# A change to a kernel

A Trainium2 kernel in raw Bass. Each change is traced through the code before it is run; then its result is given, and at the end why.

## The inputs

From the reference program:

~~~python
kernel_name = 'mk_macaron_d2_jaxref_r8_e247c4'
~~~

The reference program's inputs, by name, type and shape:

~~~text
L0_attn_x: float32 [4, 1024, 128]
L0_attn_router_w: float32 [128, 4]
L0_attn_in_w: float32 [4, 128, 772]
L0_attn_conv_w: float32 [4, 512, 4]
L0_attn_conv_b: float32 [4, 512]
L0_attn_dt_bias: float32 [4, 4]
L0_attn_A_log: float32 [4, 4]
L0_attn_D_skip: float32 [4, 4]
L0_attn_norm_w: float32 [4, 256]
L0_attn_out_w: float32 [4, 256, 128]
L0_ffn_w1s: float32 [128, 512]
L0_ffn_w2s: float32 [128, 512]
L0_ffn_w3s: float32 [512, 128]
L0_ffn_W1: float32 [8, 128, 512]
L0_ffn_W2: float32 [8, 128, 512]
L0_ffn_W3: float32 [8, 512, 128]
L0_ffn_Wg: float32 [128, 8]
L1_attn_w_q: float32 [16, 128]
L1_attn_b_q: float32 [16]
L1_attn_w_k: float32 [16, 128]
L1_attn_b_k: float32 [16]
L1_ffn_W1: float32 [8, 128, 512]
L1_ffn_b1: float32 [8, 512]
L1_ffn_W2: float32 [8, 512, 128]
L1_ffn_b2: float32 [8, 128]
L1_ffn_Wg: float32 [128, 8]
L1_ffn_bg: float32 [8]
~~~

## The kernel

This version passes the check below. Parts that the changes do not touch are left out, as marked.

~~~python
import numpy as np
import concourse.bass as bass
from concourse import mybir
from contextlib import ExitStack
F32 = mybir.dt.float32
BF16 = mybir.dt.bfloat16
I32 = mybir.dt.int32
U32 = mybir.dt.uint32
ALU = mybir.AluOpType
ACT = mybir.ActivationFunctionType
AX = mybir.AxisListType
ds = bass.ds
STAGES = ("ffn0", "mamba", "ffn0", "ffn1", "attn", "ffn1")
P = 128
D = 128
BATCH, SEQ = 4, 1024
TOK = BATCH * SEQ
NT = TOK // P
GRP = 4
NG = NT // GRP
# ... lines 21 to 27 left out
MEH = ME * MH
NM = ME + MEH
TAPS = 4
QK = 16
# ... lines 32 to 34 left out
        self.sem = ctx.enter_context(nc.semaphore(name))
# ... lines 36 to 41 left out
class Bench:
# ... lines 43 to 45 left out
    def sb(self, name, shape, dt=F32):
        return self.ctx.enter_context(self.nc.sbuf_tensor(name, shape, dt))
# ... lines 48 to 77 left out
def rounds(eng, n, lag, ring, step, fetch=None):
# ... lines 79 to 81 left out
    for t in range(lag):
        step(fixed(t), lambda behind: fetch(t, 1, behind)[0])
    with eng.Fori(0, full) as i:
        held = {}
        def ahead(q):
            def expert(behind):
                if behind not in held:
                    held[behind] = fetch(i * ring + lag, ring, behind)
# ... lines 90 to 94 left out
    for t in range(lag + full * ring, n + lag):
        step(fixed(t), lambda behind: fetch(t, 1, behind)[0])
def prepare(k, router, nr, loads, keep_rows):
    with ExitStack() as stack:
        back = k.scope(stack)("back", [P, NG, k.pending, GRP, D]) if k.pending else None
        normalised(k, back, router, nr, loads, keep_rows)
def normalised(k, back, router, nr, loads, keep_rows):
    nc = k.nc
    top, x, xn = k.pending, k.x, k.xn
# ... lines 104 to 107 left out
    transposed, xt_copied, routed, logits_kept = (
# ... lines 109 to 111 left out
    xnT, stat, mv, rstd = k.xnT, k.stat, k.mv, k.rstd
    rows = k.xn_rows.rearrange("(p t) d -> p t d", t=NT)
    ps_t, ps_r = k.ps[:, 0:2, :], k.ps[:, 2:4, :]
    k.start()
    with nc.Block() as block:
        @block.vector
        def _(dve):
            V = nc.vector
            def statistics(g):
                r = g % 2
                take_back(k, dve, g, top, back, returned)
                for j in range(GRP):
                    ins = V.bn_stats(stat[:, r, j, :], x[:, (g * GRP + j) * D:(g * GRP + j + 1) * D])
                ins.then_inc(own.sem, 1)
                dve.wait_ge(own.sem, own.at(g + 1))
                for j in range(GRP):
                    ins = V.bn_aggr(mv[:, r, j, :], stat[:, r, j, :])
                ins.then_inc(var_ready.sem, 1)
            def normalise(g):
                r = g % 2
                dve.wait_ge(rstd_ready.sem, rstd_ready.at(g + 1))
                for j in range(GRP):
                    t = g * GRP + j
                    ins = V.tensor_scalar(xn[:, t, :], x[:, t * D:(t + 1) * D],
                                          mv[:, r, j, 0:1], rstd[:, r, j:j + 1], ALU.subtract, ALU.mult)
                ins.then_inc(xn_ready.sem, 1)
            for g in range(NG + 1):
                if g < NG:
                    statistics(g)
# ... lines 141 to 153 left out
        def _(sp):
            bring_back(k, sp, top, back, returned)
            for dst, src in loads:
                sp.dma_start(dst, src, allow_slow_non_contiguous=True).then_inc(weights_in.sem, 16)
            if keep_rows:
                for g in range(NG):
                    sp.wait_ge(xn_ready.sem, xn_ready.at(g + 1))
                    sp.dma_start(rows[:, g * GRP:(g + 1) * GRP, :], xn[:, g * GRP:(g + 1) * GRP, :]).then_inc(stored.sem, 16)
# ... lines 162 to 164 left out
        def _(pe):
            def transpose(g):
                r = g % 2
                pe.wait_ge(xn_ready.sem, xn_ready.at(g + 1))
                pe.wait_ge(xt_copied.sem, xt_copied.at(g - 1))
                for j in range(GRP):
                    ins = nc.tensor.transpose(ps_t[:, r, j * P:(j + 1) * P], xn[:, g * GRP + j, :], k.ident[:, :])
                ins.then_inc(transposed.sem, 1)
            def score(g):
                r = g % 2
                pe.wait_ge(xt_copied.sem, xt_copied.at(g + 1))
                pe.wait_ge(logits_kept.sem, logits_kept.at(g - 1))
                for j in range(GRP):
                    ins = nc.tensor.matmul(ps_r[:, r, j * nr:(j + 1) * nr], xnT[:, (g * GRP + j) * P:(g * GRP + j + 1) * P],
                                           router, start=True, stop=True)
                ins.then_inc(routed.sem, 1)
            for g in range(NG + 1):
                if g < NG:
                    transpose(g)
                if g and nr:
                    score(g - 1)
        @block.scalar
        def _(act):
            def copy(g):
                act.wait_ge(transposed.sem, transposed.at(g + 1))
                nc.scalar.copy(xnT[:, g * GRP * P:(g + 1) * GRP * P], ps_t[:, g % 2, :]).then_inc(xt_copied.sem, 1)
            def keep(g):
                act.wait_ge(routed.sem, routed.at(g + 1))
                nc.scalar.copy(k.logits[:, g * GRP * nr:(g + 1) * GRP * nr], ps_r[:, g % 2, 0:GRP * nr]
                               ).then_inc(logits_kept.sem, 1)
            for g in range(NG + 1):
                if g < NG:
                    copy(g)
# ... lines 198 to 200 left out
    for s in (var_ready, rstd_ready, xn_ready, own, pool_own, transposed, xt_copied):
# ... lines 202 to 211 left out
def bring_back(k, sp, top, back, returned):
# ... lines 213 to 215 left out
    for g in range(NG):
        for c in range(top):
            sp.dma_start(back[:, g, c], kept[:, c, g * GRP:(g + 1) * GRP, :]).then_inc(returned[g].sem, 16)
def take_back(k, dve, g, top, back, returned):
# ... lines 220 to 223 left out
    if top == 1:
        xg = k.x[:, g * GRP * D:(g + 1) * GRP * D]
        V.scalar_tensor_tensor(xg, back[:, g, 0].rearrange("p j d -> p (j d)"), 0.5, xg,
# ... lines 227 to 229 left out
    for c in range(top):
        for j in range(GRP):
            t = g * GRP + j
            xt = k.x[:, t * D:(t + 1) * D]
            ins = V.scalar_tensor_tensor(xt, back[:, g, c, j, :], k.gate[:, c, t:t + 1], xt, ALU.mult, ALU.add)
# ... lines 235 to 269 left out
def route_positions(k, do, top):
    V, r4 = k.nc.vector, k.by_expert[4]
    NP = top * NT
    for c in range(top):
        cols = slice(c * NT, (c + 1) * NT)
        do(V.tensor_tensor(r4, k.by_expert[c], k.rt[3][:, :].rearrange("p (e t) -> p t e", e=NE), ALU.mult))
        do(V.tensor_reduce(k.posf[:, cols], r4, AX.X, ALU.add))
# ... lines 277 to 290 left out
def route(k, slots):
# ... lines 292 to 299 left out
    ps_rank, ps_cnt = k.ps[:, 0, 0:NE * NT], k.ps[:, 1, 0:NE * NT]
# ... lines 301 to 355 left out
def match_vector(k, dve, n, slots):
    V, r = k.nc.vector, n % 2
    cols = slice(n * GRP, (n + 1) * GRP)
    dve.wait_ge(k.lanes_put.sem, k.lanes_put.at(n - 1))
    dve.wait_ge(k.tiles_put.sem, k.tiles_put.at(n - 1))
    V.tensor_tensor(k.match[:, r, :, 0:slots], bcast(k.iota_bf[:, 0:slots], 1, GRP), bcast(k.hi[:, cols], 2, slots),
                    ALU.is_equal).then_inc(k.matched.sem, 1)
    dve.wait_ge(k.placed.sem, k.placed.at(n - 1))
    V.tensor_tensor(k.oh_lane[:, r, :, :], bcast(k.iota_bf[:, 0:P], 1, GRP), bcast(k.lo[:, cols], 2, P),
# ... lines 365 to 378 left out
def place_end(k, dve, batches, slots, top):
    V, table, own = k.nc.vector, k.ps[:, 6, 0:2 * slots], k.place_own
# ... lines 381 to 396 left out
def open_table(k, slots):
    k.nc.tensor.matmul(k.ps[:, 6, 0:2 * slots], k.ones_bf[:, :], k.zeros_bf[:, 0:2 * slots], start=True,
                       stop=False, skip_group_check=True)
def place_tensor(k, pe, n, slots):
# ... lines 401 to 403 left out
    for j in range(GRP):
        ins = k.nc.tensor.matmul(k.ps[:, 6, 0:2 * slots], k.oh_lane[:, n % 2, j, :], k.oh_slot[:, n % 2, j, 0:2 * slots],
                                 start=False, stop=False, skip_group_check=True)
    ins.then_inc(k.placed.sem, 1)
def shared(k, shared_loads, expert_loads, slots, early):
# ... lines 409 to 414 left out
    transposed, xt_copied, routed, logits_kept = (
# ... lines 416 to 421 left out
    h1, h2, py = k.ps[:, 0:2, :], k.ps[:, 2:4, :], k.ps[:, 4:6, :]
    ps_s, ps_t = k.ps[:, 6, 0:GRP * NE], k.ps[:, 7, :]
    ps_rank, ps_cnt = k.ps[:, 7, 0:NE * NT], k.ps[:, 7, NE * NT:2 * NE * NT]
    L3 = k.logits[:, 0:NT * NE].rearrange("p (t e) -> p t e", e=NE)
    stat, mv, rstd, x, xn, xnT = k.stat, k.mv, k.rstd, k.x, k.xn, k.xnT
    rows = k.xn_rows.rearrange("(p t) d -> p t d", t=NT)
# ... lines 428 to 432 left out
    with nc.Block() as block:
        @block.vector
        def _(dve):
            V = nc.vector
            do = Chain(dve, route_own)
            def statistics(g):
                r = g % 2
                for j in range(GRP):
                    ins = V.bn_stats(stat[:, r, j, :], x[:, (g * GRP + j) * D:(g * GRP + j + 1) * D])
                ins.then_inc(own.sem, 1)
                dve.wait_ge(own.sem, own.at(g + 1))
                for j in range(GRP):
                    ins = V.bn_aggr(mv[:, r, j, :], stat[:, r, j, :])
                ins.then_inc(var_ready.sem, 1)
            def normalise(g):
                r = g % 2
                dve.wait_ge(rstd_ready.sem, rstd_ready.at(g + 1))
                for j in range(GRP):
                    t = g * GRP + j
                    ins = V.tensor_scalar(xn[:, t, :], x[:, t * D:(t + 1) * D],
                                          mv[:, r, j, 0:1], rstd[:, r, j:j + 1], ALU.subtract, ALU.mult)
                ins.then_inc(xn_ready.sem, 1)
            def inner(u):
                g, b = divmod(u, FB)
# ... lines 457 to 461 left out
            def add(g):
                dve.wait_ge(down_done.sem, down_done.at(g + 1))
                xg = x[:, g * GRP * D:(g + 1) * GRP * D]
                V.scalar_tensor_tensor(xg, py[:, g % 2, :], 0.5, xg, ALU.mult, ALU.add).then_inc(added.sem, 1)
            statistics(0)
            statistics(1)
            normalise(0)
            for g in range(2, 5):
                statistics(g)
                normalise(g - 1)
            for u in range(NU):
# ... lines 473 to 475 left out
                if u in (1, 3):
                    statistics(u // 2 + 6)
                if u == 6:
                    normalise(7)
                if u == 0:
                    statistics(5)
# ... lines 482 to 523 left out
        def _(sp):
# ... lines 525 to 528 left out
            for g in range(NG):
                sp.wait_ge(xn_ready.sem, xn_ready.at(g + 1))
                sp.dma_start(rows[:, g * GRP:(g + 1) * GRP, :], xn[:, g * GRP:(g + 1) * GRP, :]).then_inc(stored.sem, 16)
# ... lines 532 to 534 left out
        def _(pe):
            def turn(g):
                pe.wait_ge(xn_ready.sem, xn_ready.at(g + 1))
                pe.wait_ge(xt_copied.sem, xt_copied.at(g))
                for j in range(GRP):
                    ins = nc.tensor.transpose(ps_t[:, j * P:(j + 1) * P], xn[:, g * GRP + j, :], k.ident[:, :])
                ins.then_inc(transposed.sem, 1)
            def score(g):
                pe.wait_ge(xt_copied.sem, xt_copied.at(g + 1))
                pe.wait_ge(logits_kept.sem, logits_kept.at(g))
                for j in range(GRP):
                    ins = nc.tensor.matmul(ps_s[:, j * NE:(j + 1) * NE], xnT[:, (g * GRP + j) * P:(g * GRP + j + 1) * P],
                                           k.wg0[:, :], start=True, stop=True)
                ins.then_inc(routed.sem, 1)
            def up_block(u):
                g, b = divmod(u, FB)
                if u == 0:
                    pe.wait_ge(shared_in.sem, shared_in.at(len(shared_loads)))
                if b == 0:
                    pe.wait_ge(xt_copied.sem, xt_copied.at(g + 1))
                pe.wait_ge(ready.sem, ready.at(u - 1))
                tokens = xnT[:, g * GRP * P:(g + 1) * GRP * P]
# ... lines 557 to 569 left out
            for u in range(NU):
# ... lines 571 to 573 left out
                if u in SCORE:
                    score(SCORE[u])
# ... lines 576 to 586 left out
        def _(act):
            def copy(g):
                act.wait_ge(transposed.sem, transposed.at(g + 1))
                nc.scalar.copy(xnT[:, g * GRP * P:(g + 1) * GRP * P], ps_t).then_inc(xt_copied.sem, 1)
            def keep(g):
                act.wait_ge(routed.sem, routed.at(g + 1))
                nc.scalar.copy(k.logits[:, g * GRP * NE:(g + 1) * GRP * NE], ps_s).then_inc(logits_kept.sem, 1)
            nc.scalar.activation(k.spare[:, 1:2], k.zero[:, 0:1], ACT.Gelu)
            copy(0)
            for u in range(NU):
# ... lines 597 to 599 left out
                if u in TURN:
                    copy(TURN[u])
# ... lines 602 to 607 left out
    for s in (var_ready, rstd_ready, xn_ready, own, pool_own, transposed, xt_copied, routed, logits_kept, stored):
# ... lines 609 to 617 left out
def experts(k, top, slots, early=0, by_token=False):
# ... lines 619 to 626 left out
    ps_t, py = k.ps[:, 0:2, 0:P], k.ps[:, 6:8, 0:D]
    h1, h2 = (k.ps[:, 2:4, :], k.ps[:, 4:6, :]) if top == 1 else (k.ps[:, 2:6, :], None)
# ... lines 629 to 633 left out
    def reader(engine):
        def fetch(t, count, behind):
            shift = behind % 4
            _, held = nc.values_load_multi_w_load_instructions(
                k.slot_expert[0:1, shift, ds(t - behind + shift, count)], engines=(engine,), min_val=0, max_val=NE - 1,
                skip_runtime_bounds_check_because="the table counts the experts whose first slot lies before a slot")
            return held
        return fetch
    k.start()
    with nc.Block() as block:
# ... lines 644 to 670 left out
        def _(pe):
            def turn(s, q, n):
                pe.wait_ge(gathered[q].sem, gathered[q].at(n + 1))
                pe.wait_ge(gT_ready.sem, gT_ready.at(s - 1))
                nc.tensor.transpose(ps_t[:, q % 2, :], k.rows_in[:, q, :], k.ident[:, :]).then_inc(transposed.sem, 1)
# ... lines 676 to 692 left out
            def down(s, q, n, e):
                pe.wait_ge(inner_ready.sem, inner_ready.at(s + 1))
                pe.wait_ge(y_ready.sem, y_ready.at(s - 1))
                for b in range(FB):
                    ins = nc.tensor.matmul(py[:, q % 2, :], k.inner_slot[:, q % RING, b * P:(b + 1) * P],
                                           w_dn[:, ds(e * (FB * D) + b * D, D)], start=(b == 0), stop=(b == FB - 1))
# ... lines 699 to 708 left out
        def _(act):
            def weights(s, q, n, e):
                act.wait_ge(up_done.sem, up_done.at(s - 1))
                nc.scalar.copy(k.w_slot[:, q % 2, :], w_up[:, ds(e * wide, wide)]).then_inc(weights_ready.sem, 1)
            def rows(s, q, n):
                act.wait_ge(transposed.sem, transposed.at(s + 1))
                act.wait_ge(up_done.sem, up_done.at(s - 1))
                nc.scalar.copy(k.gT[:, q % 2, :], ps_t[:, q % 2, :]).then_inc(gT_ready.sem, 1)
# ... lines 717 to 727 left out
            def step(at, expert):
                if at(0) and top == 2:
                    weights(*at(0), expert(0))
                if at(0):
                    rows(*at(0))
# ... lines 733 to 739 left out
        def _(dve):
# ... lines 741 to 749 left out
            def bias(s, q, n, e):
# ... lines 751 to 767 left out
            def output_biased(s, q, n, e):
# ... lines 769 to 771 left out
                V.tensor_tensor(k.y[:, q, :], py[:, q % 2, :], k.b2[:, ds(e * D, D)], ALU.add
                                ).then_inc(y_ready.sem, 1)
            def step(at, expert):
# ... lines 775 to 780 left out
                        output(*at(4))
                else:
                    if at(1):
                        bias(*at(1), expert(1))
                    if at(2):
                        silu(*at(2), expert(2))
                    if at(4):
                        output_biased(*at(4), expert(4))
            rounds(dve, slots, LEADS, RING, step, reader(mybir.EngineType.DVE))
    for s in (transposed, gT_ready, up_done, act_done, inner_ready, down_done, y_ready):
        s.close(slots)
    weights_ready.close(slots)
    if top == 2:
        biased.close(slots)
    for q in range(AHEAD):
        gathered[q].close((slots - q + AHEAD - 1) // AHEAD)
    for q in range(RING):
        stored[q].close((slots - q + RING - 1) // RING)
    k.pending = top
def attend(k, w):
# ... lines 801 to 807 stand in the diff
    w_turned, w_ready = k.counter("attn_w_turned"), k.counter("attn_w_ready")
    masks, zeros = k.counter("attn_masks"), k.counter("attn_zeros")
    projected, qk_ready = k.counter("attn_projected"), k.counter("attn_qk_ready")
    scored, summed, maxed, expd, turned, pt_ready, mixed, added = (
        k.counter(f"attn_{n}") for n in ("scored", "sum_inverted", "max_ready", "exp_done", "probs_turned",
                                        "probsT_ready", "mixed", "added"))
    own = k.counter("attn_vector_step")
    weights_in, bias_in = k.counter("weights_in", 16), k.counter("attn_bias_in", 16)
    stat_own, pool_own = k.counter("prep_vector_step"), k.counter("prep_pool_step")
    var_ready, rstd_ready, xn_ready, transposed, xt_copied = (
        k.counter(n) for n in ("prep_var_ready", "prep_rstd_ready", "prep_xn_ready", "prep_transposed", "prep_xt_copied"))
    back_counters(k)
    returned = [k.counter(f"attn_fetched{g}", 16, lead=0) for g in range(NG)]
    assert k.pending == 2
    k.pending = 0
    with ExitStack() as stack:
        S = k.scope(stack)
        back = S("back", [P, NG, 2, GRP, D])
        wqk, wT, bqk = S("wqk", [QK, 2, D]), S("wT", [P, 2, HALF]), S("bqk", [P, 2])
        qT, kT = S("qT", [P, TOK]), S("kT", [P, TOK])
        probs, pT = S("probs", [P, KEPT, SEQ]), S("pT", [P, 2, SEQ])
        keep, fill = S("keep", [P, P]), S("fill", [P, P])
        top, nmax, total, inv = S("top", [P, 2]), S("nmax", [P, 2]), S("total", [P, 8]), S("inv", [P, 2])
        shift = S("shift", [P, 2, GRP])
        x, xn, xnT, stat, mv, rstd = k.x, k.xn, k.xnT, k.stat, k.mv, k.rstd
        loads = [(wqk[:, 0, :], w["L1_attn_w_q"]), (wqk[:, 1, :], w["L1_attn_w_k"])]
# ... lines 834 to 851 stand in the diff
        k.start()
        with nc.Block() as block:
            @block.sync
            def _(sp):
                wait(sp, weights_in, len(loads))
                wait(sp, bias_in, len(biases))
            @block.gpsimd
            def _(pool):
                G = nc.gpsimd
                def deviations(g):
                    r = g % 2
                    wait(pool, var_ready, g + 1)
                    wait(pool, xn_ready, g - 1)
                    G.tensor_tensor(rstd[:, r, :], mv[:, r, :, 1], k.eps[:, 0:GRP], ALU.add).then_inc(pool_own.sem, 1)
                    wait(pool, pool_own, g * 3 + 1)
                    G.tensor_tensor(rstd[:, r, :], rstd[:, r, :], k.minus_half[:, 0:GRP], ALU.pow).then_inc(pool_own.sem, 1)
                    wait(pool, pool_own, g * 3 + 2)
                    G.tensor_tensor(shift[:, r, :], rstd[:, r, :], mv[:, r, :, 0], ALU.mult).then_inc(pool_own.sem, 1)
                    wait(pool, pool_own, g * 3 + 3)
                    G.tensor_scalar(shift[:, r, :], shift[:, r, :], -1.0, None, ALU.mult).then_inc(rstd_ready.sem, 1)
                def fetch(g, c):
                    for t in range(g * GRP, (g + 1) * GRP):
                        G.indirect_dma_start(back[:, g, c, t % GRP, :], None, k.y_rows[0:SLOTS2 * P, :],
                                             bass.IndirectOffsetOnAxis(ap=k.pos[:, c * NT + t:c * NT + t + 1], axis=0)
                                             ).then_inc(returned[g].sem, 16)
                G.memset(bqk[:, :], 0.0).then_inc(masks.sem, 1)
                fetch(0, 0)
                fetch(0, 1)
                G.affine_select(out=keep[:, :], in_=k.ones[:, :], compare_op=ALU.is_ge, fill=0.0, base=0,
                                pattern=[[-1, P]], channel_multiplier=1).then_inc(masks.sem, 1)
                wait(pool, masks, 2)
                G.tensor_scalar(fill[:, :], keep[:, :], -1.0, 10000.0 / SCALE, ALU.add, ALU.mult).then_inc(masks.sem, 1)
# ... lines 884 to 897 stand in the diff
                def take(g, c):
                    if c == 0:
                        wait(dve, returned[g], 2 * GRP)
                    else:
                        wait(dve, k.first_added, g + 1)
                    for j in range(GRP):
                        t = g * GRP + j
                        xt = x[:, t * D:(t + 1) * D]
                        ins = V.scalar_tensor_tensor(xt, back[:, g, c, j, :], k.gate[:, c, t:t + 1], xt, ALU.mult, ALU.add)
                    ins.then_inc((k.added if c else k.first_added).sem, 1)
                def statistics(g):
                    r = g % 2
                    wait(dve, k.added, g + 1)
                    wait(dve, xn_ready, g - 1)
                    for j in range(GRP):
                        ins = V.bn_stats(stat[:, r, j, :], x[:, (g * GRP + j) * D:(g * GRP + j + 1) * D])
                    ins.then_inc(stat_own.sem, 1)
                    wait(dve, stat_own, g + 1)
                    for j in range(GRP):
                        ins = V.bn_aggr(mv[:, r, j, :], stat[:, r, j, :])
                    ins.then_inc(var_ready.sem, 1)
# ... lines 919 to 921 left out
                    last = ps_s[r][:, q * P:(q + 1) * P]
                    wait(dve, scored, n + 1)
                    if n == 0:
                        wait(dve, masks, 3)
                    V.tensor_tensor(last, last, keep[:, :], ALU.mult).then_inc(own.sem, 1)
                    wait(dve, own, n * 3 + 1)
                    V.tensor_tensor(last, last, fill[:, :], ALU.add).then_inc(own.sem, 1)
                    wait(dve, own, n * 3 + 2)
                    V.tensor_reduce(top[:, r:r + 1], ps_s[r][:, 0:(q + 1) * P], AX.X, ALU.max).then_inc(own.sem, 1)
                    wait(dve, own, n * 3 + 3)
                    wait(dve, expd, n - 1)
                    V.tensor_scalar(nmax[:, r:r + 1], top[:, r:r + 1], -SCALE, None, ALU.mult).then_inc(maxed.sem, 1)
                def add(n):
                    _, _, t = block_of(n)
                    r = n % 2
                    wait(dve, expd, n + 1)
                    V.reciprocal(inv[:, r:r + 1], total[:, n % 8:n % 8 + 1]).then_inc(summed.sem, 1)
                    wait(dve, mixed, n + 1)
                    wait(dve, summed, n + 1)
# ... lines 941 to 950 stand in the diff
                    if n < N:
                        maximum(n)
                        if group_behind(FIRST, n) is not None:
                            take(group_behind(FIRST, n), 0)
                        if group_behind(SECOND, n) is not None:
                            take(group_behind(SECOND, n), 1)
                        if group_behind(STATISTICS, n) is not None:
                            statistics(group_behind(STATISTICS, n))
                wait(dve, added, N)
            @block.tensor
# ... lines 961 to 978 stand in the diff
                    for c in range(0, (q + 1) * P, 512):
                        width = min(512, (q + 1) * P - c)
                        ins = nc.tensor.matmul(ps_s[n % 2][:, c:c + width], qT[:, t * P:(t + 1) * P],
                                               kT[:, b * SEQ + c:b * SEQ + c + width], start=True, stop=True)
                    ins.then_inc(scored.sem, 1)
                def turn(n):
                    _, q, _ = block_of(n)
                    wait(pe, expd, n + 1)
                    wait(pe, pt_ready, n)
                    for c in range(q + 1):
                        ins = nc.tensor.transpose(ps_t[:, c * P:(c + 1) * P], probs[:, n % KEPT, c * P:(c + 1) * P],
                                                  k.ident[:, :])
                    ins.then_inc(turned.sem, 1)
                def mix(n):
                    b, q, _ = block_of(n)
                    wait(pe, pt_ready, n + 1)
                    wait(pe, added, n)
                    for c in range(q + 1):
                        ins = nc.tensor.matmul(ps_o, pT[:, n % 2, c * P:(c + 1) * P], xn[:, b * QB + c, :],
                                               start=(c == 0), stop=(c == q))
# ... lines 999 to 1014 stand in the diff
                    if n >= MIX:
                        mix(n - MIX)
                    if n < N and group_behind(ROWS, n) is not None:
                        rows(group_behind(ROWS, n))
                    if n < N and group_behind(PROJECT, n) is not None:
                        project(group_behind(PROJECT, n))
            @block.scalar
            def _(act):
                A = nc.scalar
                def norm(g):
                    r = g % 2
                    wait(act, rstd_ready, g + 1)
                    for j in range(GRP):
                        t = g * GRP + j
                        ins = A.activation(xn[:, t, :], x[:, t * D:(t + 1) * D], ACT.Identity,
                                           scale=rstd[:, r, j:j + 1], bias=shift[:, r, j:j + 1])
# ... lines 1031 to 1043 stand in the diff
                    wait(act, maxed, n + 1)
                    wait(act, turned, n - KEPT + 1)
                    wait(act, added, n - 7)
                    A.activation(probs[:, n % KEPT, 0:width], ps_s[n % 2][:, 0:width], ACT.Exp, scale=SCALE,
                                 bias=nmax[:, n % 2:n % 2 + 1], accum_out=total[:, n % 8:n % 8 + 1]).then_inc(expd.sem, 1)
                def copy(n):
                    _, q, _ = block_of(n)
                    width = (q + 1) * P
                    wait(act, turned, n + 1)
                    wait(act, mixed, n - 1)
                    A.copy(pT[:, n % 2, 0:width], ps_t[:, 0:width]).then_inc(pt_ready.sem, 1)
                for dst, src in loads:
                    act.dma_start(dst, src).then_inc(weights_in.sem, 16)
                wait(act, masks, 1)
                for dst, src in biases:
                    act.dma_start(dst, src, allow_slow_non_contiguous=True).then_inc(bias_in.sem, 16)
                A.activation(wT[:, :, :], k.ones[:, :].rearrange("p (a n) -> p a n", a=2), ACT.Copy, scale=0.0
# ... lines 1061 to 1073 stand in the diff
                    if n < N:
                        exponential(n)
                        if group_behind(NORM, n) is not None:
                            norm(group_behind(NORM, n))
                        if group_behind(ROWS, n) is not None:
                            copy_rows(group_behind(ROWS, n))
                        if group_behind(PROJECT, n) is not None:
                            put(group_behind(PROJECT, n))
        weights_in.close(len(loads))
        bias_in.close(len(biases))
        for s in (scored, summed, maxed, expd, turned, pt_ready, mixed, added):
            s.close(N)
        own.close(3 * N)
        w_turned.close(1)
        w_ready.close(2)
        masks.close(3)
        zeros.close(1)
        for s in (projected, qk_ready, stat_own, var_ready, rstd_ready, xn_ready, transposed, xt_copied):
            s.close(NG)
# ... lines 1093 to 1097 left out
def mamba(k, w):
    nc = k.nc
    with ExitStack() as stack:
        S = k.scope(stack)
        m = Weights()
        m.win, m.wout, m.nw = S("win", [P, ME, ZW + CW + MH]), S("wout", [P, ME, 2, D]), S("nw", [P, ME * 2])
# ... lines 1104 to 1110 left out
        m.rows = S("rows", [P, NT * P], BF16)
# ... lines 1112 to 1128 left out
def mamba_units(k, m, S):
    nc = k.nc
    N = NT * MEH
    QUADS = 6 * MEH
    EARLY_PIECES = 6
    NJ = SEQ // P
    NP = BATCH * ME
# ... lines 1136 to 1138 left out
    PIECE = 13
# ... lines 1140 to 1160 left out
    ps_acs, ps_tot = k.ps[:, 4, :], k.ps[:, 5, :]
# ... lines 1162 to 1168 left out
    def piece(n):
        first = 2 if n in (1, 3) else 0
        return k.ps[:, first:first + 2, :].rearrange("p b n -> p (b n)")
    def piece_free(n):
        return n - 1 if n < EARLY_PIECES - 1 else n
    bankZ, bankX, bankL, bankY, bankS, bankYT = (k.ps[:, i, :] for i in range(2, 8))
    bankCB, bankO = bankX[:, 3 * P:4 * P], bankYT[:, ZW:ZW + D]
    heads = lambda t: t.rearrange("p (h d) -> p h d", h=MH)
    third = k.xn[:, :, :].rearrange("p (b j) d -> p b (j d)", b=NB)
# ... lines 1178 to 1181 left out
    def wait(eng, sig, n):
        if n > 0:
            eng.wait_ge(sig.sem, sig.at(n))
    def unit(u):
        pas, j = divmod(u, NJ)
        seq, e = divmod(pas, ME)
# ... lines 1188 to 1192 left out
    FIRST = 2 * EARLY_PIECES - PIECE
    steps = range(FIRST, NU + CLOSE + 1)
    ok = lambda u: 0 <= u < NU
    k.start()
    with nc.Block() as block:
        @block.tensor
        def _(pe):
            def project(n):
                pas, blk = divmod(n, NB)
                seq, e = divmod(pas, ME)
                wait(pe, a["conv"], piece_free(n))
                for half in range(2):
                    ins = nc.tensor.matmul(piece(n)[:, half * 512:(half + 1) * 512],
                                           m.win[:, e, ZW + blk * P:ZW + (blk + 1) * P],
                                           k.xnT[:, seq * SEQ + half * 512:seq * SEQ + (half + 1) * 512],
                                           start=True, stop=True)
                inc(ins, a["proj"])
            def z_unit(u):
                _, e, _, tile = unit(u)
                wait(pe, b["z_gate"], u)
                inc(nc.tensor.matmul(bankZ[:, 0:ZW], k.xnT[:, tile * P:(tile + 1) * P], m.win[:, e, 0:ZW],
                                     start=True, stop=True), b["z"])
            def open_unit(u):
                pas, e, j, tile = unit(u)
                cols = slice(j * P, (j + 1) * P)
# ... lines 1218 to 1221 left out
                inc(nc.tensor.matmul(bankCB, channels(pas, 2)[:, cols], channels(pas, 3)[:, cols], start=True, stop=True),
                    b["cb"])
                for blk in range(3):
                    ins = nc.tensor.transpose(bankX[:, blk * P:(blk + 1) * P], channels(pas, blk)[:, cols], k.ident[:, :])
                inc(ins, b["x_turned"])
                wait(pe, b["L"], u)
                rows = m.rows[:, tile * P:(tile + 1) * P]
                nc.tensor.matmul(bankL, rows, m.pickQ[:, e, :], start=True, stop=False, skip_group_check=True)
                for h in range(MH):
                    ins = nc.tensor.matmul(bankL[:, h * P:(h + 1) * P], m.pickA[:, e * MH + h, :], rows,
                                           start=False, stop=(h == MH - 1), skip_group_check=True)
                inc(ins, b["exponent"])
            def mix_unit(u):
                pas, e, j, _ = unit(u)
                r, cols = u % 2, slice(j * P, (j + 1) * P)
# ... lines 1237 to 1241 left out
                nc.tensor.matmul(bankY[:, ZW:2 * ZW], channels(pas, 3)[:, cols], state[:, e, :], start=True, stop=True)
                for h in range(MH):
                    hd = slice(h * HD, (h + 1) * HD)
                    if h % 2 == 0:
                        blk = h // 2
                        nc.tensor.matmul(bankY[:, blk * P:(blk + 1) * P], channels(pas, blk)[:, cols],
# ... lines 1248 to 1253 left out
            def turn_unit(u):
                wait(pe, b["y2"], u + 1)
                wait(pe, b["added"], u)
                for blk in range(2):
                    ins = nc.tensor.transpose(bankYT[:, blk * P:(blk + 1) * P], y2[:, u % 8, blk * P:(blk + 1) * P],
                                              k.ident[:, :])
# ... lines 1260 to 1272 left out
            def turn_rows():
                wait(pe, consts, 5)
                wait(pe, parts_ready, 1)
                for g in range(NG):
                    wait(pe, rows_copied, g - 1)
                    for j in range(GRP):
                        ins = nc.tensor.matmul(k.ps[:, 6 + g % 2, j * P:(j + 1) * P], parts[:, g * GRP + j, :],
                                               m.identb[:, :], start=True, stop=True)
                    ins.then_inc(rows_turned.sem, 1)
            project(0)
            project(1)
            project(2)
            sums()
            project(3)
            project(4)
            turn_rows()
            project(5)
            for u in range(FIRST + ZLEAD):
# ... lines 1291 to 1296 left out
            for t in steps:
# ... lines 1298 to 1307 left out
                if piece_of(t, 0) is not None:
                    project(piece_of(t, 0))
        @block.scalar
        def _(act):
            A = nc.scalar
            def begin(n):
# ... lines 1314 to 1317 left out
                inc(A.activation(cv[:, n % 2, :], piece(n), ACT.Identity, scale=m.cw[:, c, TAPS - 1:TAPS],
                                 bias=m.cb[:, c:c + 1]), a["started"])
            def tanh_piece(n):
                wait(act, a["conv"], n + 1)
                wait(act, a["silu"], n)
                inc(A.activation(th[:, :], cv[:, n % 2, :], ACT.Tanh), a["tanh"])
            def early_gate(n):
                tanh_piece(n)
                wait(act, a["tanh"], n + 1)
                inc(A.activation(th[:, :], th[:, :], ACT.Identity, bias=k.ones[:, 0:1]), a["sigmoid"])
            def z_unit(u):
                wait(act, b["z"], u + 1)
                wait(act, b["y2"], u - 7)
                inc(A.activation(sz[:, u % 8, :], bankZ[:, 0:ZW], ACT.Tanh, scale=0.5), b["z_tanh"])
            def open_unit(u):
# ... lines 1333 to 1335 left out
                inc(A.copy(XB[:, r, :], bankX[:, 0:ZW + P]), b["XB"])
                wait(act, b["exponent"], u + 1)
                wait(act, b["M"], u - 1)
                inc(A.activation(L[:, r, :], bankL, ACT.Exp), b["L"])
            def square(u):
# ... lines 1341 to 1343 left out
                inc(A.activation(sq[:, :], y2[:, u % 8, :], ACT.Square, scale=0.5 * float(ZW) ** -0.5,
                                 accum_out=ss[:, u // GRP % 2, u % GRP:u % GRP + 1]), b["squared"])
            def close_unit(u):
                wait(act, b["yT_turned"], u + 1)
                wait(act, b["out"], u - 1)
                inc(A.copy(yT[:, u % 2, :], bankYT[:, 0:ZW]), b["yT"])
            do = Chain(act, acted)
            wait(act, to_act, 1)
            do(A.activation(u_[:, :], av[:, :], ACT.Exp, scale=-1.0))
            do(A.activation(m.rout[:, :], m.rout[:, :], ACT.Exp))
            do(A.activation(m.aneg[:, :], m.aneg[:, :], ACT.Exp))
# ... lines 1355 to 1357 left out
            do(A.activation(dt[:, :], av[:, :], ACT.Ln))
            begin(1)
            wait(act, consts, 13)
            inc(A.copy(m.pickQ[:, :, :].rearrange("p e (h l) -> p (e h) l", h=MH), bcast(sel[:, 1, :], 2, P)), picked)
            wait(act, to_act, 3)
            do(A.activation(q[:, :], u_[:, :], ACT.Ln))
            early_gate(0)
            inc(A.copy(m.pickA[:, :, :], bcast(sel[:, 0, :], 2, P)), picked)
# ... lines 1366 to 1368 left out
            do(A.activation(m.wst[:, :], av[:, :], ACT.Exp))
            do(A.activation(m.ea[:, :], dt[:, :], ACT.Exp))
            do(A.activation(m.cd[:, :], ps_tot, ACT.Exp))
            early_gate(2)
            begin(3)
            for g in range(NG):
                wait(act, rows_turned, g + 1)
                A.copy(m.rows[:, g * GRP * P:(g + 1) * GRP * P], k.ps[:, 6 + g % 2, :]).then_inc(rows_copied.sem, 1)
            early_gate(3)
            begin(4)
            for e in range(ME):
                for b_ in range(2):
                    A.activation(m.wout[:, e, b_, :], m.wout[:, e, b_, :], ACT.Copy, scale=m.nw[:, e * 2 + b_:e * 2 + b_ + 1])
            for n in range(ME * 2):
                ins = A.activation(m.diagD[:, n, :], k.ident[:, :], ACT.Copy, scale=m.dsk[:, n:n + 1])
# ... lines 1384 to 1386 left out
            for u in range(FIRST + ZLEAD):
# ... lines 1388 to 1403 left out
        def _(dve):
            V = nc.vector
            def tap(n, i):
# ... lines 1407 to 1412 left out
                back = TAPS - 1 - i
                out = cv[:, n % 2, back:SEQ]
                inc(V.scalar_tensor_tensor(out, piece(n)[:, 0:SEQ - back], m.cw[:, c, i:i + 1], out, ALU.mult, ALU.add),
# ... lines 1416 to 1451 left out
            def add(u):
# ... lines 1453 to 1455 left out
                xt = k.x[:, tile * D:(tile + 1) * D]
# ... lines 1457 to 1500 left out
            for t in (m.ea, m.cd):
                first = t[:, :].rearrange("p (b c n) -> p b c n", b=BATCH, n=MEH)[:, :, 0, :]
# ... lines 1503 to 1513 left out
            for u in range(FIRST + ZLEAD):
# ... lines 1515 to 1541 left out
        def _(pool):
            G = nc.gpsimd
            def silu_piece(n):
                pas, blk = divmod(n, NB)
# ... lines 1546 to 1581 left out
            do(G.tensor_copy(m.identb[:, :], k.ident[:, :]))
# ... lines 1583 to 1628 left out
def setup(k, w):
# ... lines 1630 to 1633 left out
    k.x, k.xnT = S("x", [P, NT * D]), S("xnT", [P, TOK])
    k.xn = S("xn", [P, NT, D])
    k.stat, k.mv, k.rstd = S("stat", [P, 2, GRP, 6]), S("mv", [P, 2, GRP, 2]), S("rstd", [P, 2, GRP])
    k.logits = S("logits", [P, NT * NM])
    k.ident, k.ones, k.zero = S("ident", [P, P]), S("ones", [P, P]), S("zero", [P, 1])
    k.ones_bf, k.zeros_bf, k.before = S("ones_bf", [P, P], BF16), S("zeros_bf", [P, 2 * SLOTS2], BF16), S("before", [P, P], BF16)
# ... lines 1640 to 1655 left out
    k.ps = k.ctx.enter_context(nc.psum_tensor("ps", [P, 8, 512], F32))
    k.xn_rows = nc.dram_tensor("xn_rows", [TOK, D], F32, kind="Internal").ap()
    k.y_rows = nc.dram_tensor("y_rows", [2 * TOK + SLOTS2 * P, D], F32, kind="Internal").ap()
# ... lines 1659 to 1667 left out
    with nc.Block() as block:
# ... lines 1669 to 1674 left out
        def _(pool):
# ... lines 1676 to 1678 left out
            do(G.affine_select(out=k.ident[:, :], in_=k.ones[:, :], compare_op=ALU.is_equal, fill=0.0, base=0,
# ... lines 1680 to 1702 left out
def store(k, S, out):
# ... lines 1704 to 1706 left out
    back = S("back", [P, NG, top, GRP, D])
# ... lines 1708 to 1710 left out
    with nc.Block() as block:
        @block.vector
        def _(dve):
            for g in range(NG):
                take_back(k, dve, g, top, back, returned)
        @block.sync
        def _(sp):
            bring_back(k, sp, top, back, returned)
            for g in range(NG):
                sp.wait_ge(k.added.sem, k.added.at(g + 1))
                sp.dma_start(by_group[:, g], k.x[:, g * GRP * D:(g + 1) * GRP * D].rearrange("p (j d) -> p j d", j=GRP)
# ... lines 1722 to 1737 left out
def ffn0(k, w):
    with ExitStack() as stack:
        S = k.scope(stack)
        k.w12, k.w3 = S("w12", [P, NE + 1, 2 * FF]), S("w3", [P, NE + 1, FB, D])
        k.gl, k.inner = S("gl", [P, 2, GRP * P]), S("inner", [P, 2, FB, GRP * P])
        k.rows_in, k.gT, k.w_slot = S("rows_in", [P, 16, D]), S("gT", [P, 2, P]), S("w_slot", [P, 2, 2 * FF])
        k.inner_slot, k.y = S("inner_slot", [P, 4, FF]), S("y", [P, 4, D])
# ... lines 1745 to 1756 left out
def ffn1(k, w, by_token):
    nc = k.nc
    done = k.counter("router_biased")
    with ExitStack() as stack:
        S = k.scope(stack)
        k.w1, k.w2 = S("w1", [P, NE, FF]), S("w2", [P, NE, FB, D])
        k.b1, k.b2 = S("b1", [P, NE * FB]), S("b2", [P, NE * D])
        k.rows_in, k.gT, k.w_slot = S("rows_in", [P, 8, D]), S("gT", [P, 2, P]), S("w_slot", [P, 2, FF])
        k.inner_slot, k.hb, k.y = S("inner_slot", [P, 4, FF]), S("hb", [P, 4, FF]), S("y", [P, 4, D])
        loads = [
            (k.w1[:, :, :], w["L1_ffn_W1"].rearrange("e d f -> d e f")),
            (k.b2[:, :], w["L1_ffn_b2"].rearrange("e d -> (e d)").unsqueeze(0).to_broadcast([P, NE * D])),
# ... lines 1769 to 1788 left out
def kernel(**inputs):
# ... lines 1790 to 1799 left out
    out = nc.dram_tensor("out_x", (BATCH, SEQ, D), _mybir.dt.float32, kind="ExternalOutput").ap()
# ... lines 1801 to 1803 left out
~~~

## The check

Each version is built for the chip and then run in the instruction-level simulator with its race detector on. The run must end, and the outputs must be finite and agree with the reference within bounds. A version can fail by a data race, a semaphore race, a deadlock, NaN or inf, wrong values, a read of memory that it has not written, or a refusal by the build. The simulator fills memory that was never written with NaN and refuses most reads of bytes that still belong to an earlier tile.

## Change 1, to the kernel above

~~~diff
--- before.py
+++ after.py
@@ -801,7 +801,7 @@
     nc = k.nc
     QB = SEQ // P
     SCALE = float(QK) ** -0.5
-    ORDER = (3, 2, 7, 1, 6, 4, 5, 0)
+    ORDER, LAST = (3, 0, 2, 1, 7, 4, 6, 5), (3, 1, 2, 7, 6, 4, 5, 0)
     N = BATCH * QB
     TURN, MIX, KEPT = 2, 3, 4
     HALF = P // 2
@@ -834,18 +834,16 @@
         biases = [(bqk[0:QK, 0:1], w["L1_attn_b_q"].unsqueeze(1)), (bqk[0:QK, 1:2], w["L1_attn_b_k"].unsqueeze(1))]
         ps_s = [k.ps[:, 2 * r:2 * r + 2, :].rearrange("p b n -> p (b n)") for r in range(2)]
         ps_t = k.ps[:, 4:6, :].rearrange("p b n -> p (b n)")
-        ps_o = k.ps[:, 6, 0:D]
-        def ps_p(g):
-            return k.ps[:, 4 if g == 1 else 7, :]
+        ps_o, ps_p = k.ps[:, 6, 0:D], k.ps[:, 7, :]
         def block_of(n):
             b, i = divmod(n, QB)
-            return b, ORDER[i], b * QB + ORDER[i]
-        FIRST, SECOND = {0: 0, 1: 1}, {0: 0, 2: 1}
-        STATISTICS, NORM = {1: 0, 3: 1}, {2: 0, 5: 1}
-        ROWS, PROJECT = {3: 0, 6: 1}, {4: 0, 7: 1}
+            q = (LAST if b == BATCH - 1 else ORDER)[i]
+            return b, q, b * QB + q
+        FIRST, SECOND, STATISTICS, NORM, ROWS, PROJECT = (
+            {4 * g - back[min(g, 3) - 1]: g for g in range(1, NG)}
+            for back in ((3, 4, 6), (3, 4, 5), (3, 4, 5), (2, 3, 4), (2, 2, 3), (1, 1, 2)))
         def group_behind(when, n):
-            b, i = divmod(n, QB)
-            return 2 * (b + 1) + when[i] if i in when and b + 1 < BATCH else None
+            return when.get(n)
         def wait(eng, signal, n):
             if n > 0:
                 eng.wait_ge(signal.sem, signal.at(n))
@@ -884,14 +882,12 @@
                 fetch(1, 0)
                 deviations(0)
                 fetch(1, 1)
-                fetch(2, 0)
-                deviations(1)
-                fetch(2, 1)
-                for g in range(2, NG):
+                for g in range(1, NG):
                     if g + 1 < NG:
                         fetch(g + 1, 0)
+                    deviations(g)
+                    if g + 1 < NG:
                         fetch(g + 1, 1)
-                    deviations(g)
             @block.vector
             def _(dve):
                 V = nc.vector
@@ -941,10 +937,9 @@
                     xt = x[:, t * D:(t + 1) * D]
                     V.scalar_tensor_tensor(xt, ps_o, inv[:, r:r + 1], xt, ALU.mult, ALU.add).then_inc(added.sem, 1)
                 V.memset(kT[HALF:, :], 0.0).then_inc(zeros.sem, 1)
-                for g in range(2):
-                    take(g, 0)
-                    take(g, 1)
-                    statistics(g)
+                take(0, 0)
+                take(0, 1)
+                statistics(0)
                 for n in range(N + MIX + 1):
                     if n > MIX:
                         add(n - MIX - 1)
@@ -961,18 +956,17 @@
             def _(pe):
                 def rows(g):
                     wait(pe, xn_ready, g + 1)
-                    if g > 1:
-                        wait(pe, qk_ready, g)
+                    wait(pe, qk_ready, g)
                     for j in range(GRP):
-                        ins = nc.tensor.transpose(ps_p(g)[:, j * P:(j + 1) * P], xn[:, g * GRP + j, :], k.ident[:, :])
+                        ins = nc.tensor.transpose(ps_p[:, j * P:(j + 1) * P], xn[:, g * GRP + j, :], k.ident[:, :])
                     ins.then_inc(transposed.sem, 1)
                 def project(g):
                     wait(pe, xt_copied, g + 1)
-                    nc.tensor.matmul(ps_p(g), wT[:, :, :].rearrange("p a n -> p (a n)"),
+                    nc.tensor.matmul(ps_p, wT[:, :, :].rearrange("p a n -> p (a n)"),
                                      xnT[:, g * GRP * P:(g + 1) * GRP * P], start=True, stop=True).then_inc(projected.sem, 1)
                 def score(n):
                     b, q, t = block_of(n)
-                    wait(pe, qk_ready, 2 * b + (1 if n % QB < 2 else 2))
+                    wait(pe, qk_ready, 2 * b + (1 if q < GRP else 2))
                     if n == 0:
                         wait(pe, zeros, 1)
                     wait(pe, expd, n - 1)
@@ -999,16 +993,13 @@
                     ins.then_inc(mixed.sem, 1)
                 wait(pe, weights_in, len(loads))
                 for i in range(2):
-                    ins = nc.tensor.transpose(ps_p(0)[:, i * QK:(i + 1) * QK], wqk[:, i, :], k.ident[0:QK, 0:QK])
+                    ins = nc.tensor.transpose(ps_p[:, i * QK:(i + 1) * QK], wqk[:, i, :], k.ident[0:QK, 0:QK])
                 ins.then_inc(w_turned.sem, 1)
                 wait(pe, w_ready, 2)
                 rows(0)
                 project(0)
-                rows(1)
-                score(0)
-                project(1)
                 for n in range(N + MIX):
-                    if 0 < n < N:
+                    if n < N:
                         score(n)
                     if 0 <= n - TURN < N:
                         turn(n - TURN)
@@ -1031,13 +1022,13 @@
                     ins.then_inc(xn_ready.sem, 1)
                 def copy_rows(g):
                     wait(act, transposed, g + 1)
-                    A.copy(xnT[:, g * GRP * P:(g + 1) * GRP * P], ps_p(g)).then_inc(xt_copied.sem, 1)
+                    A.copy(xnT[:, g * GRP * P:(g + 1) * GRP * P], ps_p).then_inc(xt_copied.sem, 1)
                 def put(g):
                     wait(act, projected, g + 1)
                     wait(act, bias_in, len(biases))
                     cols = slice(g * GRP * P, (g + 1) * GRP * P)
-                    A.activation(qT[:, cols], ps_p(g), ACT.Identity, bias=bqk[:, 0:1])
-                    A.activation(kT[0:HALF, cols], ps_p(g)[HALF:, :], ACT.Identity, bias=bqk[0:HALF, 1:2]).then_inc(qk_ready.sem, 1)
+                    A.activation(qT[:, cols], ps_p, ACT.Identity, bias=bqk[:, 0:1])
+                    A.activation(kT[0:HALF, cols], ps_p[HALF:, :], ACT.Identity, bias=bqk[0:HALF, 1:2]).then_inc(qk_ready.sem, 1)
                 def exponential(n):
                     _, q, _ = block_of(n)
                     width = (q + 1) * P
@@ -1061,13 +1052,10 @@
                              ).then_inc(w_ready.sem, 1)
                 wait(act, w_turned, 1)
                 wait(act, w_ready, 1)
-                A.copy(wT[:, :, 0:QK], ps_p(0)[:, 0:2 * QK].rearrange("p (a n) -> p a n", a=2)).then_inc(w_ready.sem, 1)
+                A.copy(wT[:, :, 0:QK], ps_p[:, 0:2 * QK].rearrange("p (a n) -> p a n", a=2)).then_inc(w_ready.sem, 1)
                 norm(0)
                 copy_rows(0)
-                norm(1)
                 put(0)
-                copy_rows(1)
-                put(1)
                 for n in range(N + TURN):
                     if n >= TURN:
                         copy(n - TURN)
~~~

### Trace

1. The hunks in diff order.
 - `ORDER` becomes (3,0,2,1,7,4,6,5), and `LAST` (3,1,2,7,6,4,5,0) is added for the last batch.
 - `ps_p` becomes bank 7 for every group, where group 1 had bank 4. `block_of` picks an order, and six dicts keyed by n name group g.
 - Pool: `fetch(g+1,0)`, `deviations(g)`, `fetch(g+1,1)` for g = 1..6, then `deviations(7)`.
 - DVE prologue: only group 0 is taken and measured.
 - PE: `rows` waits on `qk_ready` g for every g. `project` uses bank 7. `score` chooses its threshold from q.
 - PE prologue: only group 0, and `score(0)` moves into the loop.
 - ACT: `copy_rows` and `put` use the new `ps_p`. The prologue drops group 1.

2. Dict values, from `4 * g - back[min(g, 3) - 1]`, for g = 1..7:
 - FIRST 1,4,6,10,14,18,22.
 - SECOND and STATISTICS 1,4,7,11,15,19,23.
 - NORM 2,5,8,12,16,20,24.
 - ROWS 2,6,9,13,17,21,25.
 - PROJECT 3,7,10,14,18,22,26.
 Keys within each dict are distinct and below N = 32, so each group is handled once. With group 0 in the prologues, `s.close(NG)` sees eight increments. Does the loop name `back` overwrite the buffer `back`? It is local to the generator expression, so `back[:, g, c, ...]` still means the SBUF tensor.

3. Both orders are permutations of 0..7, so every tile is added to once. A block with q < 4 reads `kT[:, b * SEQ + c:...]` up to (q+1)*128 ≤ 512 columns and `xn[:, b * QB + c, :]` with c ≤ 3, all in group 2b. Its query tile is also in group 2b. The threshold 2b+1 is met after `put(2b)`. For q ≥ 4 it is 2b+2, which covers group 2b+1. A concurrent `put(2b+1)` writes other columns. Closed by `1 if q < GRP else 2`.

4. Is each projection issued on PE ahead of the score that needs it?
 - b=0: n=0..3 need 1 (prologue); n=4 needs 2, `project(1)` at n=3.
 - b=1: n=8 needs 3, `project(2)` at n=7; n=12 needs 4, `project(3)` at n=10.
 - b=2: n=16 needs 5, issued at 14; n=20 needs 6, issued at 18.
 - b=3: n=24 needs 7, issued at 22; LAST reaches q=7 at n=27 and needs 8, issued at 26.
 All come at least one iteration earlier.

5. The tightest trip is g=1. DVE at n=1 runs `maximum(1)`, both takes and `statistics(1)`. The takes wait for eight DMAs on `returned[1]`. Pool issues those as `fetch(1,0)`, `deviations(0)`, `fetch(1,1)`, and `deviations(0)` needs only `var_ready` 1, from the DVE prologue. Pool then issues `fetch(2,0)` and runs `deviations(1)` on `var_ready` 2.
 ACT at n=2 runs `copy(0)`, `exponential(2)`, `norm(1)`, `copy_rows(1)`. PE at n=2 runs `score(2)`, `turn(0)`, `rows(1)`. `copy(0)` needs `turn(0)`, and `exponential(2)` needs `maximum(2)`, which needs `score(2)`. Both PE items precede `rows(1)`, so `norm(1)` can finish. `rows(1)` then feeds `copy_rows(1)`.
 At n=3 PE runs `score(3)`, `turn(1)`, `mix(0)`, `project(1)`, and ACT runs `copy(1)`, `exponential(3)`, `put(1)`. PE's `score(4)` waits for that put. The put depends on nothing later than `project(1)`. No cycle.

6. A middle trip, g=3. DVE runs `take(3,0)` at n=6, and `take(3,1)` and `statistics(3)` at n=7. `take(3,0)` needs `fetch(3,1)`, behind `deviations(2)`, which needs `var_ready` 3 (DVE n=4) and `xn_ready` 1. The statistics wait `xn_ready` 2 is met by `norm(1)` at ACT n=2. Norm is at 8, rows at PE 9, project at 10, and PE `score(12)` follows.
 The last trip, g=7: takes at 22 and 23, norm 24, rows 25, project 26. `fetch(7,*)` surrounds `deviations(6)`, fed by `statistics(6)` at DVE 19. In every row a producer's iteration is no later than its consumer's, and where they match (n=2, g=1) step 5 orders them.

7. Do the recurring waits form a cycle with these placements? At iteration m, DVE starts with `add(m-4)`, needing `mixed` m-3 from PE iteration m-1. PE's `mix(m-3)` needs that add, which comes before `maximum(m)`. `score(m)` needs `expd` m-1, from ACT iteration m-2. `exponential(m)` needs `turned` m-3, from PE m-2, and `added` m-7, from DVE m-4. All point backward or to earlier items in the same iteration.

8. Bank 7. Weight transposes write it; ACT copies it into wT and raises `w_ready` to 2; PE waits for 2 before `rows(0)`. Then `rows(g)` writes, `copy_rows(g)` reads after `transposed` g+1, `project(g)` writes after `xt_copied` g+1, and `put(g)` reads after `projected` g+1. Could `rows(1)` overwrite what `put(0)` is reading? `wait(pe, qk_ready, g)` now applies for g=1, and the increment sits on the second of `put`'s two reads. The Trainium skill's PSUM page calls the ScalarE queue strict FIFO, so the first read is ahead of it. That page also requires guarding by bank × quadrant, which this chain does for the whole bank.
 Bank 4 now belongs to `ps_t` alone; banks 0-3 hold scores, and bank 6 the output. Scores, `ps_t`, `ps_o` and `ps_p` share no bank.

9. Slot reuse with r = g % 2. `statistics(g)` waits `xn_ready` g-1, so `norm(g-2)` is over and Pool's reads of `mv` for g-2 came before it. `rstd` and `shift` are rewritten only after Pool's same wait. `pool_own` thresholds g*3+1..3 follow ascending g. `first_added` and `k.added` counts also follow ascending g, since no `take(g+1,0)` falls between `take(g,0)` and `take(g,1)`: for g=3 these are 6 and 7, and the next is 10.

10. x. `norm(g)` on ACT reads x group g while DVE later writes it in `add`. Could an add come first? Block n's add waits `mixed`, which follows its score, `qk_ready`, `rows(g)` and `xn_ready`. For q < 4 the tile is in group 2b and the score waits for that group; for q ≥ 4 it waits for 2b+1. Takes for later groups touch other tiles. The read is ordered before the write.

11. First reads. `back` group g is read after all eight DMA completions; Pool's split around `deviations` leaves the count at 8. `kT[HALF:]` is zeroed and `score(0)` still waits `zeros`. Masks are waited for at n=0. Operand shapes are those of one bank, [128, 512], and `ps_p[HALF:, :]` keeps start partition 64. No SBUF is added.

12. Left-out lines 919-921 open `maximum`; the rest of it uses q and r as before, and nothing printed keeps `ps_p(g)` as a call.

13. Weighing: no fault was found. The riskiest new access is `rows(1)` writing bank 7 behind `put(0)`, closed by the now unconditional `wait(pe, qk_ready, g)`. Next is the same-iteration n=2 meeting of norm, rows and copy_rows, closed because `score(2)` and `turn(0)` precede `rows(1)` on PE. The forecast is that the version runs to its end with matching values.

Verdict before the run: it passes the check (chance of passing: 92 in 100).

### Result

The version passed the check. It also gave the right result on a Trainium2 chip.

## Why change 1 passed

A near version deadlocked:

~~~text
DeadlockException: Deadlock detected!
simulate(): machine quiescent with 31 timeline(s) still parked — deadlock:
  core 0 I-21524: parked on SemWait { wait: SyncWait { sync_type: semaphore, id: 112, ant_name: Some("prep_var_ready"), wait_mode: sem_ge_imm, wait_value: Some(38), wait_reg: None }, receive_overhead_ns: 35 }
  core 0 I-21768: parked on SemWait { wait: SyncWait { sync_type: semaphore, id: 240, ant_name: Some("attn_fetched2"), wait_mode: sem_ge_imm, wait_value: Some(128), wait_reg: None }, receive_overhead_ns: 7 }
[cut]
~~~

From that version to this one:

~~~diff
--- before.py
+++ after.py
@@ -841,6 +841,6 @@
             return b, q, b * QB + q
         FIRST, SECOND, STATISTICS, NORM, ROWS, PROJECT = (
-            {4 * g - (soon if g == 1 else back): g for g in range(1, NG)}
-            for soon, back in ((4, 7), (4, 6), (3, 5), (2, 4), (2, 3), (1, 2)))
+            {4 * g - back[min(g, 3) - 1]: g for g in range(1, NG)}
+            for back in ((3, 4, 6), (3, 4, 5), (3, 4, 5), (2, 3, 4), (2, 2, 3), (1, 1, 2)))
         def group_behind(when, n):
             return when.get(n)
@@ -883,12 +883,10 @@
                 deviations(0)
                 fetch(1, 1)
-                fetch(2, 0)
-                deviations(1)
-                fetch(2, 1)
-                for g in range(2, NG):
+                for g in range(1, NG):
                     if g + 1 < NG:
                         fetch(g + 1, 0)
+                    deviations(g)
+                    if g + 1 < NG:
                         fetch(g + 1, 1)
-                    deviations(g)
             @block.vector
             def _(dve):
~~~

The place that could most easily have broken is the Pool–DVE ring. `take(g, 0)` waits for all eight DMAs of its group through `wait(dve, returned[g], 2 * GRP)`, and Pool issues `fetch(2, 1)` only after `deviations(1)`, which waits for `statistics(1)`.

In the near version `FIRST` gave group 2 the value 8 - 7 = 1, and `STATISTICS` gave group 1 the value 4 - 3 = 1. In iteration 1 DVE reached `take(2, 0)` ahead of `statistics(1)`, while Pool sat in `deviations(1)` ahead of `fetch(2, 1)`. The message shows both sides: `attn_fetched2` at 128 = 8 × 16, and `prep_var_ready` at 38, likely the count for `statistics(1)`; the message does not name the instructions.

The new dicts, from `4 * g - back[min(g, 3) - 1]`, put `take(g+1, 0)` at 4, 6, 10, 14, 18, 22 and `statistics(g)` at 1, 4, 7, 11, 15, 19, always earlier. This also carries the new Pool loop, which puts every `fetch(g + 1, 1)` behind `deviations(g)`. The kernel before the change had `statistics(1)` in the DVE prologue.

The rule comes from the code: a wait must not precede, on its own queue, the work that its producer needs. The chip run also passed.

The trace in hindsight. The forecast was right. Step 6 decided it: "`take(3,0)` needs `fetch(3,1)`, behind `deviations(2)`", with statistics(2) at 4 and the take at 6.

Step 6 is false in "where they match (n=2, g=1)". Takes and statistics also match at n=1 and n=4, and SECOND equals STATISTICS for every g; these run in order on DVE. Rows with `copy_rows`, and project with `put`, share an iteration for every g.

The pair that failed in the near version, `take(2, 0)` against `statistics(1)`, was not written out; here it is 4 against 1. Step 12 rested on left-out lines 919 to 921, and the pass settles that doubt for the simulator and the chip run.

To carry over. When a software-pipelined schedule is re-timed, check for each DMA wait which compute step the issuing queue runs ahead of that DMA, and that the waiting engine produces that step's input earlier in its own order.
